# Reordered SBUF overlay of the CIN and deep phases, with deep transposes, gathers and the phase handover rescheduled

A Trainium2 kernel in raw Bass, reviewed for correctness before it was run.

## The reference

~~~python
import numpy as np
import jax
import jax.numpy as jnp
def _softmax(x, axis=-1):
    return jax.nn.softmax(x, axis=axis)
def _gelu(x):
    return jax.nn.gelu(x, approximate=True)
def _silu(x):
    return jax.nn.silu(x)
def _sigmoid(x):
    return jax.nn.sigmoid(x)
def _layernorm(x, axis=-1, eps=1e-05):
    m = jnp.mean(x, axis=axis, keepdims=True)
    v = jnp.var(x, axis=axis, keepdims=True)
    return (x - m) / jnp.sqrt(v + eps)
def _scatter_add(tgt, idx, src, axis=0):
    return tgt.at[idx].add(src)
def _segment_sum(src, seg, n):
    return jax.ops.segment_sum(src, seg, n)
kernel_name = 'mk_rec_standalone_d1_rec_r8_aa93ec'
def setup_inputs(seed: int=0):
    np.random.seed(seed)
    _w = jnp.asarray
    def _rec_inputs():
        import jax
        import jax.numpy as jnp
        _rk = jax.random.key(seed)
        r_dense = -0.000171701 + 0.999137 * jax.random.normal(jax.random.fold_in(_rk, 1), (2048, 13), jnp.float32)
        r_sparse = jnp.stack([jax.random.randint(jax.random.fold_in(jax.random.fold_in(_rk, 2), 0), (2048,), 0, 9998, jnp.int32), jax.random.randint(jax.random.fold_in(jax.random.fold_in(_rk, 2), 1), (2048,), 2, 1250, jnp.int32), jax.random.randint(jax.random.fold_in(jax.random.fold_in(_rk, 2), 2), (2048,), 9, 9998, jnp.int32), jax.random.randint(jax.random.fold_in(jax.random.fold_in(_rk, 2), 3), (2048,), 2, 9995, jnp.int32), jax.random.randint(jax.random.fold_in(jax.random.fold_in(_rk, 2), 4), (2048,), 1, 9995, jnp.int32), jax.random.randint(jax.random.fold_in(jax.random.fold_in(_rk, 2), 5), (2048,), 1, 1250, jnp.int32), jax.random.randint(jax.random.fold_in(jax.random.fold_in(_rk, 2), 6), (2048,), 0, 9999, jnp.int32), jax.random.randint(jax.random.fold_in(jax.random.fold_in(_rk, 2), 7), (2048,), 0, 1250, jnp.int32), jax.random.randint(jax.random.fold_in(jax.random.fold_in(_rk, 2), 8), (2048,), 5, 9997, jnp.int32), jax.random.randint(jax.random.fold_in(jax.random.fold_in(_rk, 2), 9), (2048,), 1, 9999, jnp.int32), jax.random.randint(jax.random.fold_in(jax.random.fold_in(_rk, 2), 10), (2048,), 1, 9995, jnp.int32), jax.random.randint(jax.random.fold_in(jax.random.fold_in(_rk, 2), 11), (2048,), 2, 9997, jnp.int32), jax.random.randint(jax.random.fold_in(jax.random.fold_in(_rk, 2), 12), (2048,), 1, 9999, jnp.int32), jax.random.randint(jax.random.fold_in(jax.random.fold_in(_rk, 2), 13), (2048,), 2, 9995, jnp.int32), jax.random.randint(jax.random.fold_in(jax.random.fold_in(_rk, 2), 14), (2048,), 6, 1250, jnp.int32), jax.random.randint(jax.random.fold_in(jax.random.fold_in(_rk, 2), 15), (2048,), 0, 1250, jnp.int32), jax.random.randint(jax.random.fold_in(jax.random.fold_in(_rk, 2), 16), (2048,), 1, 9997, jnp.int32), jax.random.randint(jax.random.fold_in(jax.random.fold_in(_rk, 2), 17), (2048,), 2, 9996, jnp.int32), jax.random.randint(jax.random.fold_in(jax.random.fold_in(_rk, 2), 18), (2048,), 4, 1250, jnp.int32), jax.random.randint(jax.random.fold_in(jax.random.fold_in(_rk, 2), 19), (2048,), 3, 9993, jnp.int32), jax.random.randint(jax.random.fold_in(jax.random.fold_in(_rk, 2), 20), (2048,), 2, 9993, jnp.int32), jax.random.randint(jax.random.fold_in(jax.random.fold_in(_rk, 2), 21), (2048,), 2, 1250, jnp.int32), jax.random.randint(jax.random.fold_in(jax.random.fold_in(_rk, 2), 22), (2048,), 6, 1250, jnp.int32), jax.random.randint(jax.random.fold_in(jax.random.fold_in(_rk, 2), 23), (2048,), 0, 9999, jnp.int32), jax.random.randint(jax.random.fold_in(jax.random.fold_in(_rk, 2), 24), (2048,), 4, 9999, jnp.int32), jax.random.randint(jax.random.fold_in(jax.random.fold_in(_rk, 2), 25), (2048,), 0, 9999, jnp.int32)], axis=1)
        return (r_dense, r_sparse)
    r_dense, r_sparse = _rec_inputs()
    def _L0_rec_setup():
        import jax, jax.numpy as jnp
        import numpy as np
        B, M, V, E, ND = (512, 26, 1250, 32, 13)
        CIN_LAYERS = (128, 128)
        DEEP = (1024, 512, 256)
        DEEP_IN = M * E + ND
        CIN_CORES = sum((h - h // 2 for h in CIN_LAYERS))
        def _xdeepfm(sparse, dense, tables, lin_sparse_w, lin_dense_w, conv1_w, conv1_b, conv2_w, conv2_b, cin_w, cin_b, W1, b1, W2, b2, W3, b3, deep_w, deep_b, bias):
            feat_idx = jnp.arange(M)
            emb = tables[feat_idx, sparse]
            linear_out = lin_sparse_w[feat_idx, sparse].sum(-1) + dense @ lin_dense_w
            x0 = emb
            xk = emb
            res = []
            for w, bb in ((conv1_w, conv1_b), (conv2_w, conv2_b)):
                h = xk.shape[1]
                hp = jnp.einsum('bhd,bmd->bhmd', xk, x0).reshape(-1, h * M, E)
                xn = jax.nn.sigmoid(jnp.einsum('oi,bid->bod', w, hp) + bb[None, :, None])
                half = xn.shape[1] // 2
                xk = xn[:, :half]
                res.append(xn[:, half:])
            cin_feat = jnp.concatenate(res, axis=1).sum(-1)
            cin_out = (cin_feat @ cin_w + cin_b)[:, 0]
            deep_x = jnp.concatenate([emb.reshape(-1, M * E), dense], axis=-1)
            h1 = jnp.tanh(deep_x @ W1 + b1)
            h2 = jnp.tanh(h1 @ W2 + b2)
            h3 = jnp.tanh(h2 @ W3 + b3)
            deep_out = (h3 @ deep_w + deep_b)[:, 0]
            return linear_out + cin_out + deep_out + bias[0]
        key = jax.random.key(seed)
        ks = jax.random.split(key, 20)
        def n(k, shp, s=0.05):
            return jax.random.normal(k, shp, dtype=jnp.float32) * s
        inp = {}
        inp['sparse'] = jax.random.randint(ks[0], (B, M), 0, V)
        inp['dense'] = jax.random.normal(ks[1], (B, ND), dtype=jnp.float32)
        inp['tables'] = n(ks[2], (M, V, E))
        inp['lin_sparse_w'] = n(ks[3], (M, V))
        inp['lin_dense_w'] = n(ks[4], (ND,))
        inp['conv1_w'] = n(ks[5], (CIN_LAYERS[0], M * M))
        inp['conv1_b'] = jnp.zeros((CIN_LAYERS[0],), jnp.float32)
        inp['conv2_w'] = n(ks[6], (CIN_LAYERS[1], CIN_LAYERS[0] // 2 * M))
        inp['conv2_b'] = jnp.zeros((CIN_LAYERS[1],), jnp.float32)
        inp['cin_w'] = n(ks[7], (CIN_CORES, 1))
        inp['cin_b'] = jnp.zeros((1,), jnp.float32)
        dims = [DEEP_IN] + list(DEEP)
        inp['W1'] = n(ks[8], (dims[0], dims[1]))
        inp['b1'] = jnp.zeros((dims[1],), jnp.float32)
        inp['W2'] = n(ks[9], (dims[1], dims[2]))
        inp['b2'] = jnp.zeros((dims[2],), jnp.float32)
        inp['W3'] = n(ks[10], (dims[2], dims[3]))
        inp['b3'] = jnp.zeros((dims[3],), jnp.float32)
        inp['deep_w'] = n(ks[11], (dims[3], 1))
        inp['deep_b'] = jnp.zeros((1,), jnp.float32)
        inp['bias'] = jnp.zeros((1,), jnp.float32)
        return inp
    _L0_rec_all = _L0_rec_setup()
    _L0_rec_in = {k: v for k, v in _L0_rec_all.items() if k in ('tables', 'lin_sparse_w', 'lin_dense_w', 'conv1_w', 'conv1_b', 'conv2_w', 'conv2_b', 'cin_w', 'cin_b', 'W1', 'b1', 'W2', 'b2', 'W3', 'b3', 'deep_w', 'deep_b', 'bias')}
    del _L0_rec_all
    return {'r_dense': r_dense, 'r_sparse': r_sparse, 'L0_rec_tables': _L0_rec_in['tables'], 'L0_rec_lin_sparse_w': _L0_rec_in['lin_sparse_w'], 'L0_rec_lin_dense_w': _L0_rec_in['lin_dense_w'], 'L0_rec_conv1_w': _L0_rec_in['conv1_w'], 'L0_rec_conv1_b': _L0_rec_in['conv1_b'], 'L0_rec_conv2_w': _L0_rec_in['conv2_w'], 'L0_rec_conv2_b': _L0_rec_in['conv2_b'], 'L0_rec_cin_w': _L0_rec_in['cin_w'], 'L0_rec_cin_b': _L0_rec_in['cin_b'], 'L0_rec_W1': _L0_rec_in['W1'], 'L0_rec_b1': _L0_rec_in['b1'], 'L0_rec_W2': _L0_rec_in['W2'], 'L0_rec_b2': _L0_rec_in['b2'], 'L0_rec_W3': _L0_rec_in['W3'], 'L0_rec_b3': _L0_rec_in['b3'], 'L0_rec_deep_w': _L0_rec_in['deep_w'], 'L0_rec_deep_b': _L0_rec_in['deep_b'], 'L0_rec_bias': _L0_rec_in['bias']}
def reference(r_dense, r_sparse, L0_rec_tables, L0_rec_lin_sparse_w, L0_rec_lin_dense_w, L0_rec_conv1_w, L0_rec_conv1_b, L0_rec_conv2_w, L0_rec_conv2_b, L0_rec_cin_w, L0_rec_cin_b, L0_rec_W1, L0_rec_b1, L0_rec_W2, L0_rec_b2, L0_rec_W3, L0_rec_b3, L0_rec_deep_w, L0_rec_deep_b, L0_rec_bias):
    import jax
    import jax.numpy as jnp
    def _L0_rec_ref(sparse, dense, tables, lin_sparse_w, lin_dense_w, conv1_w, conv1_b, conv2_w, conv2_b, cin_w, cin_b, W1, b1, W2, b2, W3, b3, deep_w, deep_b, bias):
        import jax, jax.numpy as jnp
        import numpy as np
        B, M, V, E, ND = (512, 26, 1250, 32, 13)
        CIN_LAYERS = (128, 128)
        DEEP = (1024, 512, 256)
        DEEP_IN = M * E + ND
        CIN_CORES = sum((h - h // 2 for h in CIN_LAYERS))
        def _xdeepfm(sparse, dense, tables, lin_sparse_w, lin_dense_w, conv1_w, conv1_b, conv2_w, conv2_b, cin_w, cin_b, W1, b1, W2, b2, W3, b3, deep_w, deep_b, bias):
            feat_idx = jnp.arange(M)
            emb = tables[feat_idx, sparse]
            linear_out = lin_sparse_w[feat_idx, sparse].sum(-1) + dense @ lin_dense_w
            x0 = emb
            xk = emb
            res = []
            for w, bb in ((conv1_w, conv1_b), (conv2_w, conv2_b)):
                h = xk.shape[1]
                hp = jnp.einsum('bhd,bmd->bhmd', xk, x0).reshape(-1, h * M, E)
                xn = jax.nn.sigmoid(jnp.einsum('oi,bid->bod', w, hp) + bb[None, :, None])
                half = xn.shape[1] // 2
                xk = xn[:, :half]
                res.append(xn[:, half:])
            cin_feat = jnp.concatenate(res, axis=1).sum(-1)
            cin_out = (cin_feat @ cin_w + cin_b)[:, 0]
            deep_x = jnp.concatenate([emb.reshape(-1, M * E), dense], axis=-1)
            h1 = jnp.tanh(deep_x @ W1 + b1)
            h2 = jnp.tanh(h1 @ W2 + b2)
            h3 = jnp.tanh(h2 @ W3 + b3)
            deep_out = (h3 @ deep_w + deep_b)[:, 0]
            return linear_out + cin_out + deep_out + bias[0]
        return _xdeepfm(sparse, dense, tables, lin_sparse_w, lin_dense_w, conv1_w, conv1_b, conv2_w, conv2_b, cin_w, cin_b, W1, b1, W2, b2, W3, b3, deep_w, deep_b, bias)
    y = _L0_rec_ref(r_sparse, r_dense, L0_rec_tables, L0_rec_lin_sparse_w, L0_rec_lin_dense_w, L0_rec_conv1_w, L0_rec_conv1_b, L0_rec_conv2_w, L0_rec_conv2_b, L0_rec_cin_w, L0_rec_cin_b, L0_rec_W1, L0_rec_b1, L0_rec_W2, L0_rec_b2, L0_rec_W3, L0_rec_b3, L0_rec_deep_w, L0_rec_deep_b, L0_rec_bias)
    return y
_drawn_inputs = setup_inputs
def setup_inputs(seed=0):
    import zlib
    import numpy as np
    out = dict(_drawn_inputs(seed))
    spreads = {'L0_rec_conv1_b': (0.0, 0.408),
     'L0_rec_conv2_b': (0.0, 0.344),
     'L0_rec_b1': (0.0, 0.8),
     'L0_rec_b2': (0.0, 0.8),
     'L0_rec_b3': (0.0, 0.8)}
    factors = {'r_dense': 3.433,
     'L0_rec_tables': 8.0,
     'L0_rec_lin_sparse_w': 4.042,
     'L0_rec_lin_dense_w': 4.359,
     'L0_rec_conv1_w': 8.0,
     'L0_rec_conv2_w': 8.0,
     'L0_rec_W1': 2.692,
     'L0_rec_W3': 3.826,
     'L0_rec_deep_w': 2.855}
    for name, (base, spread) in spreads.items():
        noise = np.random.default_rng([zlib.crc32(name.encode()), seed]).standard_normal(out[name].shape)
        drawn = base * np.exp(spread * noise) if base else spread * noise
        out[name] = jnp.asarray(drawn.astype(out[name].dtype))
    for name, factor in factors.items():
        out[name] = (out[name] * factor).astype(out[name].dtype)
    return out
~~~

## The kernel before

This version passed the check below.

Parts that the change does not touch are left out, as marked.

~~~python
from contextlib import ExitStack
import numpy as np
import concourse.bass as bass
from concourse import mybir
F32 = mybir.dt.float32
BF16 = mybir.dt.bfloat16
F32R = mybir.dt.float32r
I32 = mybir.dt.int32
ALU = mybir.AluOpType
ACT = mybir.ActivationFunctionType
AX_X = mybir.AxisListType.X
P = 128
B, M, V, D, ND = 2048, 26, 1250, 32, 13
ROW = D + 1
TILES = B // P
STEP_D = 8
STEPS = D // STEP_D
COLS = STEP_D * P
CHUNK = 512
H = 64
PARTS = 3
PM = PARTS * M
PAIRS = M // 2
K1 = 3
F1N, F2N, F3N = 1024, 512, 256
KD = 7
DEEP_ROWS = M * ROW + ND
LAST_E = M * ROW - (KD - 1) * P
LAST_K = LAST_E + ND
GROUPS = B // CHUNK
ACCS = [(0, m) for m in range(F1N // P)] + [(1, m) for m in range(F2N // P)] + [(2, m) for m in range(F3N // P)]
LAYER_ROWS = (KD, F1N // P, F2N // P)
HIDDEN = (F1N + F2N) // P
assert len(ACCS) % 2 == 0
HP_SLOTS = 4
K_SLOTS = 3
UNITS = ["A", 0, 1, ("K", 0), 2, ("K", 1), 3, ("K", 2), 4, 5, 6, 7, 8, 9, 10, 11, 12]
UNITS_LAST = [u for u in UNITS if isinstance(u, int)]
BY_DMA = [2, 3, 4, 6, 9, 11]
BY_POOL = [7, 10]
XB_SLOTS = 3
XP_SLOTS = 2
L2_LAG = 4
K_LAG = 6
PROLOGUE_UNITS = 1 + K1
POS_TURN = 13
POS_DEEP = (2, 6)
# ... lines 48 to 70 left out
N_SPREADS = count(is_spread, UNITS, len(UNITS))
N_MULTIPLIED = count(is_multiplied, UNITS, len(UNITS))
def build(nc, table, sparse, dense_t, lin_dense, pair_a, pair_b, w2rows, conv1_b, conv2_b, cin_w,
          scalars, W1, b1, W2, b2, W3, b3, deep_w, sel_first, sel_second, sel_pair, ident_b, ident_f,
          out):
    with ExitStack() as ctx:
        def sb(name, shape, dt=F32):
            return ctx.enter_context(nc.sbuf_tensor(name, shape, dt))
        def pb(name, shape, dt=F32):
            return ctx.enter_context(nc.psum_tensor(name, shape, dt))
        def sem(name):
            return ctx.enter_context(nc.semaphore(name))
# ... lines 83 to 97 left out
        IDX_N = TILES * M
# ... lines 99 to 101 left out
        field_base = at_start(IDX_N, IDX_N, "p (t m) -> p t m", m=M).bitcast(I32)
        wrapped = at_start(IDX_N, 2 * IDX_N, "p (t m) -> p t m", m=M)
        w1a = at_start(K1 * P, 3 * IDX_N, "p (k o) -> p k o", k=K1)
        w1b = at_start(K1 * P, 3 * IDX_N + K1 * P, "p (k o) -> p k o", k=K1)
        cin = ExitStack()
        def sc(name, shape, dt=F32):
            return cin.enter_context(nc.sbuf_tensor(name, shape, dt))
        idx_all = sc("idx_all", [P, TILES, M], I32)
        idx_stage = sc("idx_stage", [P, M], I32)
        idb = sc("idb", [P, P], BF16)
        selA = sc("selA", [PM, P], BF16)
        selK = sc("selK", [PM, K1, P], BF16)
        selJ = sc("selJ", [PM, PAIRS, P], BF16)
        w1s = sc("w1s", [P, K1, P])
        w2s = sc("w2s", [P, PAIRS, H])
        bias1 = sc("bias1", [P, 1])
        bias2 = sc("bias2", [P, 1])
        emb = sc("emb", [P, M, ROW])
        rem = sc("rem", [P, M, D])
        parts = sc("parts", [P, D, PM], BF16)
        x0t = [sc(f"x0t{i}", [PM, COLS], BF16) for i in range(2)]
        first = [sc(f"first{i}", [P, COLS]) for i in range(2)]
        xk = [sc(f"xk{i}", [P, COLS]) for i in range(2)]
        r1 = [sc(f"r1_{i}", [H, COLS]) for i in range(2)]
        r2 = [sc(f"r2_{i}", [P, CHUNK]) for i in range(2)]
        tmp1 = sc("tmp1", [H, P])
        tmp2 = sc("tmp2", [P, P])
        xb = [sc(f"xb{i}", [P, COLS]) for i in range(XB_SLOTS)]
        xp = [sc(f"xp{i}", [P, COLS]) for i in range(XP_SLOTS)]
        hp = [sc(f"hp{i}", [P, COLS]) for i in range(HP_SLOTS)]
        pp = [sc(f"pp{i}", [P, COLS]) for i in range(len(BY_POOL))]
        kp = [sc(f"kp{i}", [P, COLS]) for i in range(K_SLOTS)]
        cin.close()
        w_raw.append(sb("w_raw1", [P, F1N // P, P]))
        w_hi = [sb(f"w_hi{i}", [P, F1N // P, P], F32R) for i in range(2)]
        w_lo = [sb(f"w_lo{i}", [P, F1N // P, P], F32R) for i in range(2)]
        x_hi = sb("x_hi", [P, KD, CHUNK], F32R)
        x_lo = sb("x_lo", [P, KD, CHUNK], F32R)
        h_raw = [sb(f"h_raw{i}", [P, CHUNK]) for i in range(2)]
        h_hi = sb("h_hi", [P, HIDDEN, CHUNK], F32R)
        h_lo = sb("h_lo", [P, HIDDEN, CHUNK], F32R)
        h3 = sb("h3", [P, F3N // P, B])
        rows = nc.dram_tensor("x0_rows", (2, M, COLS), F32, kind="Internal").ap()
        bc = [pb(f"bc{i}", [P, COLS]) for i in range(2)]
        xn = pb("xn", [P, COLS])
        y2 = pb("y2", [P, CHUNK])
        tr = pb("tr", [P, CHUNK])
        tr_b = tr[:, :].bitcast(BF16)
        idx_loaded = sem("idx_loaded")
# ... lines 151 to 209 left out
        def k_slot(sl, k):
            return ((sl + 1) * K1 + k) % K_SLOTS
        def filled_through(per_step, slots, s, sl, slot):
            before = sum(i % slots == slot for i in range(sl * per_step))
            return (s - sl) * (16 * per_step // slots) + 16 * before
        def filled_by(per_step, slots, s, sl, n):
            return (s - sl) * (16 * per_step // slots) + 16 * ((sl * per_step + n) // slots + 1)
        for by, slots in ((BY_DMA, XB_SLOTS), (BY_POOL, XP_SLOTS)):
            assert STEPS * len(by) % slots == 0 and 16 * len(by) % slots == 0
        SPLITS = 4
        GATHER_RUN = -(-M // (2 * len(BY_POOL)))
        GATHERED = 16 * M
        def part(i):
            return parts[:, :, i * M:(i + 1) * M].rearrange("p d m -> p m d")
        def over_tiles(eng, tile):
            tile(0, True, False)
            with eng.Fori(1, TILES - 1) as t:
                tile(t, False, False)
            tile(TILES - 1, False, True)
        N_ACC = len(ACCS)
        def over_groups(eng, group):
# ... lines 231 to 234 left out
        X_AFTER = {F1N // P + i: range(2 * i, min(2 * i + 2, KD)) for i in range(-(-KD // 2))}
# ... lines 236 to 241 left out
        ALL_STEPS = TILES * STEPS
        @block.sync
        def _(sp):
# ... lines 245 to 254 left out
            for dst, src in ((idf[:, :], ident_f),
                             (deep_t[LAST_E:LAST_K, KD - 1, :], dense_t),
                             (bd1[:, :], b1), (bd2[:, :], b2), (bd3[:, :], b3)):
                sp.dma_start(dst, src).then_inc(deep_loaded, 16)
            for dst, src in ((wdo[:, :], deep_w),
                             (cw1[0:H, :], cin_w[0:H, :]), (cw2[0:H, :], cin_w[H:2 * H, :]),
# ... lines 261 to 270 left out
            def write_rows(s, sl):
                sp.wait_ge(first_copied, s + 1)
                hold()
                sp.dma_start(rows[sl % 2, :, :], first[sl % 2][0:M, :]).then_inc(rows_written, 16)
            def spread_rows(sl, unit):
                return rows[sl % 2, 2 * unit:2 * unit + 2, :].unsqueeze(1).to_broadcast([2, H, COLS])
            def fill(s, sl, by, n, is_first):
                if by == BY_DMA:
                    slot = (sl * len(BY_DMA) + n) % XB_SLOTS
                    if n >= XB_SLOTS:
                        units = UNITS_LAST if is_final(s) else UNITS
                        sp.wait_ge(multiplied, multiplied_by(s, units.index(BY_DMA[n - XB_SLOTS]), units))
                        hold()
                    elif not is_first:
                        sp.wait_ge(multiplied, multiplied_by(s - 1, UNITS.index(BY_DMA[n - XB_SLOTS])))
                        hold()
                    sp.dma_start(xb[slot][:, :], spread_rows(sl, BY_DMA[n])).then_inc(filled[slot], 16)
                else:
                    slot = (sl * len(BY_POOL) + n) % XP_SLOTS
                    if not is_first:
                        sp.wait_ge(pool_multiplied, s * len(BY_POOL) + (n - XP_SLOTS + 1))
                        hold()
                    sp.dma_start(xp[slot][:, :], spread_rows(sl, BY_POOL[n])).then_inc(filled_p[slot], 16)
            fills = []
            for by, slots in ((BY_DMA, XB_SLOTS), (BY_POOL, XP_SLOTS)):
# ... lines 296 to 300 left out
            write_rows(0, 0)
            sp.wait_ge(rows_written, 16)
            for _, ahead, by, n in fills:
                if ahead:
                    fill(0, 0, by, n, True)
            def tile(t, is_first, is_last):
                for sl in range(STEPS):
                    s = t * STEPS + sl
                    final = is_last and sl == STEPS - 1
                    if not final:
                        if not (is_first and sl == 0):
                            for i in range(XB_SLOTS):
                                sp.wait_ge(filled[i], filled_through(len(BY_DMA), XB_SLOTS, s, sl, i))
                                hold()
                            for i in range(XP_SLOTS):
                                sp.wait_ge(filled_p[i], filled_through(len(BY_POOL), XP_SLOTS, s, sl, i))
                                hold()
                        write_rows(s + 1, sl + 1)
                    written = False
                    for _, ahead, by, n in fills:
                        if ahead and not written and not final:
                            sp.wait_ge(rows_written, s * 16 + 32)
                            hold()
                            written = True
                        if not ahead:
                            fill(s, sl, by, n, False)
                        elif not final:
                            fill(s + 1, sl + 1, by, n, False)
            over_tiles(sp, tile)
            sp.wait_ge(contracted, ALL_STEPS * PAIRS)
            sp.wait_ge(y2_read, ALL_STEPS)
            sp.wait_ge(r1_added, TILES * (STEPS - 1))
            sp.wait_ge(r2_added, TILES * (STEPS - 1))
            load_weights(1)
            def deep_group(g, is_first, is_last):
                for a in range(N_ACC):
                    if not (is_last and a + 2 >= N_ACC):
                        sp.wait_ge(w_low, g * N_ACC + (a + 1))
                        hold()
                        load_weights((a + 2) % N_ACC)
            over_groups(sp, deep_group)
            sp.wait_ge(row_ready, GROUPS)
# ... lines 343 to 346 left out
        def _(pool):
            nc.gpsimd.iota(field_base, [[0, TILES], [V, M]], base=0, channel_multiplier=0).then_inc(iota_done, 1)
            def hold():
                pool.sem_inc(pool_held, 1)
            def stage(t):
                hold()
                nc.gpsimd.tensor_copy(idx_stage[:, :], idx_all[:, bass.ds(t, 1), :].rearrange("p a m -> p (a m)")).then_inc(idx_staged, 1)
                pool.wait_ge(idx_staged, t + 1)
                hold()
            def gather(fields):
                for m in fields:
                    nc.gpsimd.indirect_dma_start(
                        out=emb[:, m, :], out_offset=None, in_=table,
                        in_offset=bass.IndirectOffsetOnAxis(ap=idx_stage[:, m:m + 1], axis=0)).then_inc(gathered, 16)
            def split_parts(t):
                pool.wait_ge(split, t * SPLITS + 1)
                nc.gpsimd.tensor_tensor(rem[:, :, :], emb[:, :, 0:D], part(0), ALU.subtract).then_inc(split, 1)
                pool.wait_ge(split, t * SPLITS + 3)
                nc.gpsimd.tensor_tensor(part(2), rem[:, :, :], part(1), ALU.subtract).then_inc(split, 1)
            def multiply(t, sl, n, is_start):
                s = t * STEPS + sl
                slot = (sl * len(BY_POOL) + n) % XP_SLOTS
                if n == 0:
                    pool.wait_ge(xn_read, s + 1)
                pool.wait_ge(filled_p[slot], filled_by(len(BY_POOL), XP_SLOTS, s, sl, n))
                if not is_start:
                    pool.wait_ge(contracted, contracted_by(s - 1, UNITS.index(BY_POOL[n])))
                nc.gpsimd.tensor_tensor(pp[n][:, :], xp[slot][:, :], xk[sl % 2][:, :], ALU.mult).then_inc(pool_multiplied, 1)
            pool.wait_ge(idx_step, 4)
            stage(0)
            gather(range(M))
            def tile(t, is_first, is_last):
                if not is_last:
                    pool.wait_ge(split, t * SPLITS + SPLITS)
                    pool.wait_ge(deep_turned, t * 2 + 2)
                    pool.wait_ge(lin_done, t + 1)
                    stage(t + 1)
                for n in range(2 * len(BY_POOL)):
                    if not is_last:
                        gather(range(n * GATHER_RUN, min(M, (n + 1) * GATHER_RUN)))
                    multiply(t, n // len(BY_POOL), n % len(BY_POOL), is_first and n < len(BY_POOL))
                if not is_last:
                    split_parts(t + 1)
                for sl in (2, 3):
                    for n in range(len(BY_POOL)):
                        multiply(t, sl, n, False)
            over_tiles(pool, tile)
        @block.vector
        def _(dve):
# ... lines 396 to 399 left out
            dve.wait_ge(idx_step, 2)
            nc.vector.tensor_scalar(wrapped, wrapped, 0.0, float(V - 1), ALU.max, ALU.min).then_inc(idx_step, 1)
            dve.wait_ge(idx_step, 3)
            dve.wait_ge(iota_done, 1)
# ... lines 404 to 408 left out
            dve.wait_ge(gathered, GATHERED)
            nc.vector.tensor_copy(part(0), emb[:, :, 0:D]).then_inc(split, 1)
            dve.wait_ge(split, 1)
            nc.vector.tensor_tensor(rem[:, :, :], emb[:, :, 0:D], part(0), ALU.subtract).then_inc(split, 1)
            dve.wait_ge(split, 2)
            nc.vector.tensor_copy(part(1), rem[:, :, :]).then_inc(split, 1)
            dve.wait_ge(split, 3)
            nc.vector.tensor_tensor(part(2), rem[:, :, :], part(1), ALU.subtract).then_inc(split, 1)
            def sum_linear(t):
                dve.wait_ge(gathered, t * GATHERED + GATHERED)
                nc.vector.tensor_reduce(lin_sum[:, bass.ds(t, 1)], emb[:, :, D], AX_X, ALU.add).then_inc(lin_done, 1)
            sum_linear(0)
            def k_product(s, sl, k, spread_count, slot, is_early):
# ... lines 422 to 424 left out
                if not is_early:
                    dve.wait_ge(k_contracted, k_by(s, k) - K_SLOTS)
                nc.vector.tensor_tensor(kp[k_slot(sl, k)][:, :], bc[slot][:, :], first[(sl + 1) % 2][:, :], ALU.mult).then_inc(k_made, 1)
            for k in range(K1):
                k_product(-1, -1, k, 2 + k, (1 + k) % 2, k < K_SLOTS)
            def reduce_r1(t, sl):
                s = t * STEPS + sl
                dve.wait_ge(xn_read, s + 1)
                if sl > 0:
                    if sl > 1 or not isinstance(t, int) or t > 0:
                        dve.wait_ge(r1_added, t * (STEPS - 1) + (sl - 1))
                    dst = tmp1[:, :]
                else:
                    dst = sum1[0:H, bass.ds(t * P, P)]
                nc.vector.tensor_reduce(dst, r1[sl % 2][:, :].rearrange("p (q b) -> p b q", b=P), AX_X, ALU.add).then_inc(r1_reduced, 1)
            def add_r1(t, sl):
                dve.wait_ge(r1_reduced, t * STEPS + (sl + 1))
                acc = sum1[0:H, bass.ds(t * P, P)]
                nc.vector.tensor_tensor(acc, acc, tmp1[:, :], ALU.add).then_inc(r1_added, 1)
            def reduce_r2(t, sl):
                s = t * STEPS + sl
                dve.wait_ge(y2_read, s + 1)
                if sl > 0:
                    if sl > 1 or not isinstance(t, int) or t > 0:
                        dve.wait_ge(r2_added, t * (STEPS - 1) + (sl - 1))
                    dst = tmp2[:, :]
                else:
                    dst = sum2[:, bass.ds(t * P, P)]
                nc.vector.tensor_reduce(dst, r2[sl % 2][:, :].rearrange("p (q b) -> p b q", b=P), AX_X, ALU.add).then_inc(r2_reduced, 1)
            def add_r2(t, sl):
                dve.wait_ge(r2_reduced, t * STEPS + (sl + 1))
                acc = sum2[:, bass.ds(t * P, P)]
                nc.vector.tensor_tensor(acc, acc, tmp2[:, :], ALU.add).then_inc(r2_added, 1)
            def tile(t, is_first, is_last):
                for sl in range(STEPS):
                    s = t * STEPS + sl
# ... lines 461 to 463 left out
                    for pos, unit in enumerate(units):
                        if is_k(unit):
                            k_product(s, sl, unit[1], spread_by(s, pos), bc_slot(sl, units, pos), False)
                        elif is_multiplied(unit):
# ... lines 468 to 472 left out
                            else:
                                n = BY_DMA.index(unit)
                                xb_slot = (sl * len(BY_DMA) + n) % XB_SLOTS
                                x = xb[xb_slot]
                                dve.wait_ge(filled[xb_slot], filled_by(len(BY_DMA), XB_SLOTS, s, sl, n))
                            mine = [u for u in units if is_multiplied(u)]
                            at = mine.index(unit)
                            if at >= HP_SLOTS:
                                dve.wait_ge(contracted, contracted_by(s, units.index(mine[at - HP_SLOTS]), units))
                            elif not start:
                                dve.wait_ge(contracted, contracted_by(s - 1, UNITS.index(mine[at - HP_SLOTS])))
                            nc.vector.tensor_tensor(hp[hp_slot(sl, units, pos)][:, :], x[:, :], xk[sl % 2][:, :], ALU.mult).then_inc(multiplied, 1)
                        if unit == 1:
                            reduce_r1(t, sl)
                        if unit == 4 and sl:
                            add_r1(t, sl)
                        if unit == 6 and not start:
                            reduce_r2(*before)
                        if unit == 8 and not start and before[1]:
                            add_r2(*before)
                        if unit == 5 and sl == STEPS - 1 and not is_last:
                            sum_linear(t + 1)
            over_tiles(dve, tile)
            reduce_r2(TILES - 1, STEPS - 1)
            add_r2(TILES - 1, STEPS - 1)
            def lower_x(g, k):
                dve.wait_ge(x_high, g * KD + (k + 1))
                rows = x_tile(k)
                nc.vector.tensor_tensor(x_lo[rows, k, :], deep_t[rows, k, bass.ds(g * CHUNK, CHUNK)], x_hi[rows, k, :],
                                        ALU.subtract).then_inc(x_low, 1)
            def lower_w(g, a):
                dve.wait_ge(w_high, g * N_ACC + (a + 1))
                ks = slice(0, LAYER_ROWS[ACCS[a % N_ACC][0]])
                nc.vector.tensor_tensor(w_lo[a % 2][:, ks, :], w_raw[a % 2][:, ks, :], w_hi[a % 2][:, ks, :],
                                        ALU.subtract).then_inc(w_low, 1)
            lower_w(0, 0)
            for k in range(KD):
                lower_x(0, k)
            def deep_group(g, is_first, is_last):
                for a in range(N_ACC):
                    if not (is_last and a == N_ACC - 1):
                        lower_w(g, a + 1)
                    if a < HIDDEN:
                        dve.wait_ge(h_high, g * HIDDEN + (a + 1))
                        nc.vector.tensor_tensor(h_lo[:, a, :], h_raw[a % 2][:, :], h_hi[:, a, :], ALU.subtract).then_inc(h_low, 1)
                    if a in X_AFTER and not is_last:
                        for k in X_AFTER[a]:
                            lower_x(g + 1, k)
            over_groups(dve, deep_group)
        @block.tensor
        def _(pe):
            def turn_x0(sl):
                for q in range(STEP_D):
                    last = nc.tensor.transpose(tr_b[0:PM, q * P:(q + 1) * P], parts[:, sl * STEP_D + q, :], idb[:, :])
                last.then_inc(x0t_turned, 1)
            def turn_deep(half):
                numbers = emb[:, :, :].rearrange("p m e -> p (m e)")
                for i, k in enumerate((range(4), range(4, KD))[half]):
                    n = min(P, M * ROW - k * P)
                    last = nc.tensor.transpose(tr[0:n, i * P:(i + 1) * P], numbers[:, k * P:k * P + n], idf[:, :])
                last.then_inc(deep_turned, 1)
            def broadcast(unit, slot, sl):
                x = x0t[sl % 2] if is_l2(unit) else x0t[(sl + 1) % 2]
# ... lines 536 to 539 left out
                last.then_inc(spread, 1)
            def contract_k(s, sl, k, is_first):
                if k == 0 and not is_first:
                    pe.wait_ge(xn_read, s + 1)
                pe.wait_ge(k_made, k_by(s, k))
                for c in range(2):
                    cols = slice(c * CHUNK, (c + 1) * CHUNK)
                    last = nc.tensor.matmul(xn[:, cols], w1s[:, k, :], kp[k_slot(sl, k)][:, cols],
                                            start=(k == 0), stop=(k == K1 - 1))
                last.then_inc(k_contracted, 1)
            def contract(s, sl, pos, units, is_start):
                unit = units[pos]
                if unit == 0 and not is_start:
                    pe.wait_ge(y2_read, s)
                if unit in BY_POOL:
                    n = BY_POOL.index(unit)
                    pe.wait_ge(pool_multiplied, s * len(BY_POOL) + (n + 1))
                    src = pp[n]
                else:
# ... lines 559 to 564 left out
            pe.wait_ge(sel_loaded, SEL_LOADED)
            pe.wait_ge(split, SPLITS)
            turn_x0(0)
            pe.wait_ge(x0t_copied, 1)
            broadcast("A", 0, -1)
            broadcast(("K", 0), 1, -1)
            turn_x0(1)
            pe.wait_ge(first_copied, 1)
            broadcast(("K", 1), 0, -1)
            pe.wait_ge(k_made, 1)
            broadcast(("K", 2), 1, -1)
            pe.wait_ge(w1_step, 1)
            for k in range(K1):
                contract_k(-1, -1, k, True)
            pe.wait_ge(deep_loaded, DEEP_LOADED)
            pe.wait_ge(x0t_copied, 2)
            turn_deep(0)
            pe.wait_ge(deep_copied, 1)
            turn_deep(1)
            pe.wait_ge(w2_loaded, W2_LOADED)
            def tile(t, is_first, is_last):
                for sl in range(STEPS):
                    s = t * STEPS + sl
                    start = is_first and sl == 0
                    final = is_last and sl == STEPS - 1
                    units = UNITS_LAST if final else UNITS
                    for pos, unit in enumerate(units):
                        if pos == 0:
                            pe.wait_ge(x0t_copied, s + (1 if final else 2))
                        if is_spread(unit):
                            mine = [q for q in range(len(units)) if is_spread(units[q])]
# ... lines 596 to 598 left out
                            if at < 2 and start:
                                pe.wait_ge(k_made, K1 - 1 + at)
                            elif of == "A":
                                pe.wait_ge(first_copied, ss + 2)
                            elif is_k(of):
                                pe.wait_ge(k_made, k_by(ss, of[1]))
                            else:
                                pe.wait_ge(multiplied, multiplied_by(ss, q, us))
                            broadcast(unit, bc_slot(sl, units, pos), sl)
                        if sl == STEPS - 1 and not is_last and pos in POS_DEEP:
                            half = POS_DEEP.index(pos)
                            if half:
                                pe.wait_ge(deep_copied, t * 2 + 3)
                            turn_deep(half)
                        if pos == POS_TURN and not (is_last and sl >= 2):
                            if sl == STEPS - 1 or (is_first and sl == 0):
                                pe.wait_ge(deep_copied, t * 2 + (4 if sl else 2))
                            if sl == 2:
                                pe.wait_ge(split, t * SPLITS + 2 * SPLITS)
                            turn_x0((sl + 2) % STEPS)
                        if pos >= K_LAG and is_k(units[pos - K_LAG]):
                            contract_k(s, sl, units[pos - K_LAG][1], False)
                        if pos >= L2_LAG and is_l2(units[pos - L2_LAG]):
                            contract(s, sl, pos - L2_LAG, units, start)
# ... lines 623 to 627 left out
            over_tiles(pe, tile)
            def deep_group(g, is_first, is_last):
                for a, (layer, m) in enumerate(ACCS):
                    pe.wait_ge(w_high, g * N_ACC + (a + 1))
# ... lines 632 to 635 left out
                    for k in range(rows):
                        part = x_tile(k) if layer == 0 else slice(0, P)
                        if layer == 0:
                            hi, lo, at = x_hi, x_lo, k
                            if m == 0:
                                pe.wait_ge(x_high, g * KD + (k + 1))
                                pe.wait_ge(x_low, g * KD + (k + 1))
                        else:
                            hi, lo, at = h_hi, h_lo, (layer - 1) * (F1N // P) + k
# ... lines 645 to 650 left out
                    last.then_inc(acc_ready, 1)
            pe.wait_ge(multiplied, ALL_STEPS * N_MULTIPLIED)
            over_groups(pe, deep_group)
            pe.wait_ge(end_loaded, END_LOADED)
            pe.wait_ge(xn_read, ALL_STEPS)
            pe.wait_ge(r1_reduced, ALL_STEPS)
            pe.wait_ge(r1_added, TILES * (STEPS - 1))
            pe.wait_ge(r2_added, TILES * (STEPS - 1))
            pe.wait_ge(lin_done, TILES)
            terms = [(cw1[:, :], sum1[:, :]), (cw2[:, :], sum2[:, :])]
            terms += [(wdo[:, k:k + 1], h3[:, k, :]) for k in range(F3N // P)]
            for n, (w, x) in enumerate(terms):
                if n == 2:
                    pe.wait_ge(act_done, GROUPS * N_ACC)
                for g in range(GROUPS):
                    nc.tensor.matmul(xn[32 * g:32 * g + 1, 0:CHUNK], w, x[:, g * CHUNK:(g + 1) * CHUNK],
                                     start=(n == 0), stop=False, skip_group_check=True)
            for c in range(CHUNK // P):
                for g in range(GROUPS):
                    t = g * (CHUNK // P) + c
                    last = nc.tensor.matmul(xn[32 * g:32 * g + 1, c * P:(c + 1) * P], lin_sum[:, t:t + 1], idf[:, :],
                                            start=False, stop=True, skip_group_check=True)
            last.then_inc(out_ready, 1)
        @block.scalar
        def _(act):
            act.wait_ge(w1_loaded, W1_LOADED)
            def copy_x0(s, sl):
                act.wait_ge(x0t_turned, s + 1)
                nc.scalar.activation(x0t[sl % 2][:, :], tr_b[0:PM, :], ACT.Copy).then_inc(x0t_copied, 1)
            def copy_deep(t, half):
                act.wait_ge(deep_turned, t * 2 + (half + 1))
                cols = bass.ds(t * P, P)
                if half == 0:
                    nc.scalar.activation(deep_t[:, 0:4, cols], tr[:, :].rearrange("p (k b) -> p k b", b=P),
                                         ACT.Copy).then_inc(deep_copied, 1)
                else:
                    nc.scalar.activation(deep_t[:, 4:6, cols], tr[:, 0:2 * P].rearrange("p (k b) -> p k b", b=P), ACT.Copy)
                    nc.scalar.activation(deep_t[0:LAST_E, 6, cols], tr[0:LAST_E, 2 * P:3 * P],
                                         ACT.Copy).then_inc(deep_copied, 1)
            def read_xn(slot):
                nc.scalar.activation(xk[slot][0:H, :], xn[0:H, :], ACT.Sigmoid, bias=bias1[0:H, :])
                nc.scalar.activation(xk[slot][H:P, :], xn[0:H, :], ACT.Sigmoid, bias=bias1[0:H, :])
                nc.scalar.activation(r1[slot][:, :], xn[H:P, :], ACT.Sigmoid, bias=bias1[H:P, :]).then_inc(xn_read, 1)
            def read_y2(s, slot, is_early):
                act.wait_ge(contracted, s * PAIRS + PAIRS)
                if not is_early:
                    act.wait_ge(r2_reduced, s - 1)
                nc.scalar.activation(r2[slot][:, :], y2[:, :], ACT.Sigmoid, bias=bias2[:, :]).then_inc(y2_read, 1)
            copy_x0(0, 0)
            act.wait_ge(spread, 1)
            nc.scalar.activation(first[0][:, :], bc[0][:, :], ACT.Copy).then_inc(first_copied, 1)
            copy_x0(1, 1)
            act.wait_ge(k_contracted, K1)
            read_xn(0)
            copy_deep(0, 0)
            copy_deep(0, 1)
            act.wait_ge(w2_loaded, W2_LOADED)
            def tile(t, is_first, is_last):
                for sl in range(STEPS):
                    s = t * STEPS + sl
                    start = is_first and sl == 0
                    final = is_last and sl == STEPS - 1
                    if not final:
                        pos = UNITS.index("A")
                        act.wait_ge(spread, spread_by(s, pos))
                        if not start:
                            act.wait_ge(k_made, s * K1)
                            act.wait_ge(rows_written, s * 16)
                        nc.scalar.activation(first[(sl + 1) % 2][:, :], bc[bc_slot(sl, UNITS, pos)][:, :],
                                             ACT.Copy).then_inc(first_copied, 1)
                    if not start:
                        read_y2(s - 1, (sl + 1) % 2, is_first and sl <= 2)
                    if final:
                        continue
                    if sl == STEPS - 1:
                        copy_deep(t + 1, 0)
                        copy_deep(t + 1, 1)
                    if sl == 2 and not is_last:
                        act.wait_ge(gathered, t * GATHERED + 2 * GATHERED)
                        act.wait_ge(x0t_turned, t * STEPS + STEPS)
                        nc.scalar.activation(part(0), emb[:, :, 0:D], ACT.Copy).then_inc(split, 1)
                        act.wait_ge(split, t * SPLITS + (SPLITS + 2))
                        nc.scalar.activation(part(1), rem[:, :, :], ACT.Copy).then_inc(split, 1)
                    if not (is_last and sl >= 2):
                        act.wait_ge(spread, s * N_SPREADS + (PROLOGUE_UNITS + N_SPREADS))
                        copy_x0(s + 2, sl + 2)
                    act.wait_ge(k_contracted, k_by(s, K1 - 1))
                    if not start:
                        act.wait_ge(multiplied, s * N_MULTIPLIED)
                        act.wait_ge(pool_multiplied, s * len(BY_POOL))
                        act.wait_ge(r1_reduced, s)
                    read_xn((sl + 1) % 2)
            over_tiles(act, tile)
            read_y2(ALL_STEPS - 1, (ALL_STEPS - 1) % 2, False)
            act.wait_ge(deep_loaded, DEEP_LOADED)
            act.wait_ge(r1_added, TILES * (STEPS - 1))
            act.wait_ge(r2_added, TILES * (STEPS - 1))
            def upper_x(g, k):
                rows = x_tile(k)
                nc.scalar.activation(x_hi[rows, k, :], deep_t[rows, k, bass.ds(g * CHUNK, CHUNK)],
                                     ACT.Copy).then_inc(x_high, 1)
            def upper_w(g, a):
                act.wait_ge(w_loaded[a % 2], weights_by(g, a))
                ks = slice(0, LAYER_ROWS[ACCS[a % N_ACC][0]])
                nc.scalar.activation(w_hi[a % 2][:, ks, :], w_raw[a % 2][:, ks, :], ACT.Copy).then_inc(w_high, 1)
            upper_w(0, 0)
            for k in range(KD):
                upper_x(0, k)
            def deep_group(g, is_first, is_last):
                for a, (layer, m) in enumerate(ACCS):
                    base = g * N_ACC
                    if not (is_last and a == N_ACC - 1):
                        if not (is_first and a == 0):
                            act.wait_ge(acc_ready, base + a)
                        upper_w(g, a + 1)
                    act.wait_ge(acc_ready, base + (a + 1))
                    bias = (bd1, bd2, bd3)[layer][:, m:m + 1]
                    if a >= HIDDEN:
                        nc.scalar.activation(h3[:, m, bass.ds(g * CHUNK, CHUNK)], bc[a % 2][:, 0:CHUNK], ACT.Tanh,
                                             bias=bias).then_inc(act_done, 1)
                    else:
                        if not (is_first and a < 2):
                            act.wait_ge(h_low, g * HIDDEN + (a - 1))
                        nc.scalar.activation(h_raw[a % 2][:, :], bc[a % 2][:, 0:CHUNK], ACT.Tanh, bias=bias).then_inc(act_done, 1)
                        act.wait_ge(act_done, base + (a + 1))
                        nc.scalar.activation(h_hi[:, a, :], h_raw[a % 2][:, :], ACT.Copy).then_inc(h_high, 1)
# ... lines 777 to 782 left out
            for g in range(GROUPS):
                r = slice(32 * g, 32 * g + 1)
                nc.scalar.activation(orow[r, :], xn[r, 0:CHUNK], ACT.Identity, bias=bias_out[r, :]).then_inc(row_ready, 1)
def kernel(r_dense, r_sparse, L0_rec_tables, L0_rec_lin_sparse_w, L0_rec_lin_dense_w, L0_rec_conv1_w,
           L0_rec_conv1_b, L0_rec_conv2_w, L0_rec_conv2_b, L0_rec_cin_w, L0_rec_cin_b, L0_rec_W1, L0_rec_b1,
# ... lines 788 to 818 left out
    ins = {
# ... lines 820 to 822 left out
        "scalars": np.tile(np.concatenate([f(L0_rec_cin_b), f(L0_rec_deep_b), f(L0_rec_bias)]), (P, 1)),
# ... lines 824 to 831 left out
    for name, a in ins.items():
        a = np.ascontiguousarray(a)
        arrays[name] = a
        args.append(nc.dram_tensor(name, a.shape, _mybir.dt.from_np(a.dtype), kind="ExternalInput").ap())
    args.append(nc.dram_tensor("result", (B,), _mybir.dt.float32, kind="ExternalOutput").ap())
# ... lines 837 to 840 left out
~~~

## The change

The change shortens the start-up and the handover between the CIN phase and the deep MLP. The temporary CIN tensors are reordered so that the buffers which die early lie under `x_hi`, `x_lo` and `w_raw1`. The split of the deep input and the second weight load can then begin before the last `read_y2` and its reductions. The first tile's deep transposes move from the prologue into step 0, the first tile's next-tile gathers start after two Pool products, and an early Sigmoid on a single column pulls the table load forward.

~~~diff
--- before.py
+++ after.py
@@ -107,37 +107,37 @@
         def sc(name, shape, dt=F32):
             return cin.enter_context(nc.sbuf_tensor(name, shape, dt))
         idx_all = sc("idx_all", [P, TILES, M], I32)
         idx_stage = sc("idx_stage", [P, M], I32)
+        emb = sc("emb", [P, M, ROW])
+        rem = sc("rem", [P, M, D])
+        parts = sc("parts", [P, D, PM], BF16)
+        first = [sc(f"first{i}", [P, COLS]) for i in range(2)]
+        kp = [sc(f"kp{i}", [P, COLS]) for i in range(K_SLOTS)]
         idb = sc("idb", [P, P], BF16)
         selA = sc("selA", [PM, P], BF16)
         selK = sc("selK", [PM, K1, P], BF16)
         selJ = sc("selJ", [PM, PAIRS, P], BF16)
         w1s = sc("w1s", [P, K1, P])
         w2s = sc("w2s", [P, PAIRS, H])
         bias1 = sc("bias1", [P, 1])
         bias2 = sc("bias2", [P, 1])
-        emb = sc("emb", [P, M, ROW])
-        rem = sc("rem", [P, M, D])
-        parts = sc("parts", [P, D, PM], BF16)
+        xb = [sc(f"xb{i}", [P, COLS]) for i in range(XB_SLOTS)]
+        xp = [sc(f"xp{i}", [P, COLS]) for i in range(XP_SLOTS)]
+        pp = [sc(f"pp{i}", [P, COLS]) for i in range(len(BY_POOL))]
+        hp = [sc(f"hp{i}", [P, COLS]) for i in range(HP_SLOTS)]
         x0t = [sc(f"x0t{i}", [PM, COLS], BF16) for i in range(2)]
-        first = [sc(f"first{i}", [P, COLS]) for i in range(2)]
         xk = [sc(f"xk{i}", [P, COLS]) for i in range(2)]
         r1 = [sc(f"r1_{i}", [H, COLS]) for i in range(2)]
         r2 = [sc(f"r2_{i}", [P, CHUNK]) for i in range(2)]
         tmp1 = sc("tmp1", [H, P])
         tmp2 = sc("tmp2", [P, P])
-        xb = [sc(f"xb{i}", [P, COLS]) for i in range(XB_SLOTS)]
-        xp = [sc(f"xp{i}", [P, COLS]) for i in range(XP_SLOTS)]
-        hp = [sc(f"hp{i}", [P, COLS]) for i in range(HP_SLOTS)]
-        pp = [sc(f"pp{i}", [P, COLS]) for i in range(len(BY_POOL))]
-        kp = [sc(f"kp{i}", [P, COLS]) for i in range(K_SLOTS)]
         cin.close()
+        x_hi = sb("x_hi", [P, KD, CHUNK], F32R)
+        x_lo = sb("x_lo", [P, KD, CHUNK], F32R)
         w_raw.append(sb("w_raw1", [P, F1N // P, P]))
         w_hi = [sb(f"w_hi{i}", [P, F1N // P, P], F32R) for i in range(2)]
         w_lo = [sb(f"w_lo{i}", [P, F1N // P, P], F32R) for i in range(2)]
-        x_hi = sb("x_hi", [P, KD, CHUNK], F32R)
-        x_lo = sb("x_lo", [P, KD, CHUNK], F32R)
         h_raw = [sb(f"h_raw{i}", [P, CHUNK]) for i in range(2)]
         h_hi = sb("h_hi", [P, HIDDEN, CHUNK], F32R)
         h_lo = sb("h_lo", [P, HIDDEN, CHUNK], F32R)
         h3 = sb("h3", [P, F3N // P, B])
@@ -216,9 +216,8 @@
             return (s - sl) * (16 * per_step // slots) + 16 * ((sl * per_step + n) // slots + 1)
         for by, slots in ((BY_DMA, XB_SLOTS), (BY_POOL, XP_SLOTS)):
             assert STEPS * len(by) % slots == 0 and 16 * len(by) % slots == 0
         SPLITS = 4
-        GATHER_RUN = -(-M // (2 * len(BY_POOL)))
         GATHERED = 16 * M
         def part(i):
             return parts[:, :, i * M:(i + 1) * M].rearrange("p d m -> p m d")
         def over_tiles(eng, tile):
@@ -327,11 +326,8 @@
                         elif not final:
                             fill(s + 1, sl + 1, by, n, False)
             over_tiles(sp, tile)
             sp.wait_ge(contracted, ALL_STEPS * PAIRS)
-            sp.wait_ge(y2_read, ALL_STEPS)
-            sp.wait_ge(r1_added, TILES * (STEPS - 1))
-            sp.wait_ge(r2_added, TILES * (STEPS - 1))
             load_weights(1)
             def deep_group(g, is_first, is_last):
                 for a in range(N_ACC):
                     if not (is_last and a + 2 >= N_ACC):
@@ -375,16 +371,18 @@
             pool.wait_ge(idx_step, 4)
             stage(0)
             gather(range(M))
             def tile(t, is_first, is_last):
-                if not is_last:
-                    pool.wait_ge(split, t * SPLITS + SPLITS)
-                    pool.wait_ge(deep_turned, t * 2 + 2)
-                    pool.wait_ge(lin_done, t + 1)
-                    stage(t + 1)
+                early = len(BY_POOL) if is_first else 0
+                run = -(-M // (2 * len(BY_POOL) - early))
                 for n in range(2 * len(BY_POOL)):
-                    if not is_last:
-                        gather(range(n * GATHER_RUN, min(M, (n + 1) * GATHER_RUN)))
+                    if n == early and not is_last:
+                        pool.wait_ge(split, t * SPLITS + SPLITS)
+                        pool.wait_ge(deep_turned, t * 2 + 2)
+                        pool.wait_ge(lin_done, t + 1)
+                        stage(t + 1)
+                    if n >= early and not is_last:
+                        gather(range((n - early) * run, min(M, (n - early + 1) * run)))
                     multiply(t, n // len(BY_POOL), n % len(BY_POOL), is_first and n < len(BY_POOL))
                 if not is_last:
                     split_parts(t + 1)
                 for sl in (2, 3):
@@ -492,10 +490,8 @@
                             add_r2(*before)
                         if unit == 5 and sl == STEPS - 1 and not is_last:
                             sum_linear(t + 1)
             over_tiles(dve, tile)
-            reduce_r2(TILES - 1, STEPS - 1)
-            add_r2(TILES - 1, STEPS - 1)
             def lower_x(g, k):
                 dve.wait_ge(x_high, g * KD + (k + 1))
                 rows = x_tile(k)
                 nc.vector.tensor_tensor(x_lo[rows, k, :], deep_t[rows, k, bass.ds(g * CHUNK, CHUNK)], x_hi[rows, k, :],
@@ -504,11 +500,13 @@
                 dve.wait_ge(w_high, g * N_ACC + (a + 1))
                 ks = slice(0, LAYER_ROWS[ACCS[a % N_ACC][0]])
                 nc.vector.tensor_tensor(w_lo[a % 2][:, ks, :], w_raw[a % 2][:, ks, :], w_hi[a % 2][:, ks, :],
                                         ALU.subtract).then_inc(w_low, 1)
-            lower_w(0, 0)
             for k in range(KD):
                 lower_x(0, k)
+            lower_w(0, 0)
+            reduce_r2(TILES - 1, STEPS - 1)
+            add_r2(TILES - 1, STEPS - 1)
             def deep_group(g, is_first, is_last):
                 for a in range(N_ACC):
                     if not (is_last and a == N_ACC - 1):
                         lower_w(g, a + 1)
@@ -576,12 +574,8 @@
             pe.wait_ge(w1_step, 1)
             for k in range(K1):
                 contract_k(-1, -1, k, True)
             pe.wait_ge(deep_loaded, DEEP_LOADED)
-            pe.wait_ge(x0t_copied, 2)
-            turn_deep(0)
-            pe.wait_ge(deep_copied, 1)
-            turn_deep(1)
             pe.wait_ge(w2_loaded, W2_LOADED)
             def tile(t, is_first, is_last):
                 for sl in range(STEPS):
                     s = t * STEPS + sl
@@ -604,12 +598,12 @@
                                 pe.wait_ge(k_made, k_by(ss, of[1]))
                             else:
                                 pe.wait_ge(multiplied, multiplied_by(ss, q, us))
                             broadcast(unit, bc_slot(sl, units, pos), sl)
-                        if sl == STEPS - 1 and not is_last and pos in POS_DEEP:
+                        if pos in POS_DEEP and (start or (sl == STEPS - 1 and not is_last)):
                             half = POS_DEEP.index(pos)
                             if half:
-                                pe.wait_ge(deep_copied, t * 2 + 3)
+                                pe.wait_ge(deep_copied, 1 if start else t * 2 + 3)
                             turn_deep(half)
                         if pos == POS_TURN and not (is_last and sl >= 2):
                             if sl == STEPS - 1 or (is_first and sl == 0):
                                 pe.wait_ge(deep_copied, t * 2 + (4 if sl else 2))
@@ -673,8 +667,9 @@
             last.then_inc(out_ready, 1)
         @block.scalar
         def _(act):
             act.wait_ge(w1_loaded, W1_LOADED)
+            nc.scalar.activation(xk[0][:, 0:1], bias1[:, :], ACT.Sigmoid)
             def copy_x0(s, sl):
                 act.wait_ge(x0t_turned, s + 1)
                 nc.scalar.activation(x0t[sl % 2][:, :], tr_b[0:PM, :], ACT.Copy).then_inc(x0t_copied, 1)
             def copy_deep(t, half):
@@ -701,10 +696,8 @@
             nc.scalar.activation(first[0][:, :], bc[0][:, :], ACT.Copy).then_inc(first_copied, 1)
             copy_x0(1, 1)
             act.wait_ge(k_contracted, K1)
             read_xn(0)
-            copy_deep(0, 0)
-            copy_deep(0, 1)
             act.wait_ge(w2_loaded, W2_LOADED)
             def tile(t, is_first, is_last):
                 for sl in range(STEPS):
                     s = t * STEPS + sl
@@ -721,11 +714,11 @@
                     if not start:
                         read_y2(s - 1, (sl + 1) % 2, is_first and sl <= 2)
                     if final:
                         continue
-                    if sl == STEPS - 1:
-                        copy_deep(t + 1, 0)
-                        copy_deep(t + 1, 1)
+                    if start or sl == STEPS - 1:
+                        copy_deep(0 if start else t + 1, 0)
+                        copy_deep(0 if start else t + 1, 1)
                     if sl == 2 and not is_last:
                         act.wait_ge(gathered, t * GATHERED + 2 * GATHERED)
                         act.wait_ge(x0t_turned, t * STEPS + STEPS)
                         nc.scalar.activation(part(0), emb[:, :, 0:D], ACT.Copy).then_inc(split, 1)
@@ -740,23 +733,23 @@
                         act.wait_ge(pool_multiplied, s * len(BY_POOL))
                         act.wait_ge(r1_reduced, s)
                     read_xn((sl + 1) % 2)
             over_tiles(act, tile)
-            read_y2(ALL_STEPS - 1, (ALL_STEPS - 1) % 2, False)
-            act.wait_ge(deep_loaded, DEEP_LOADED)
-            act.wait_ge(r1_added, TILES * (STEPS - 1))
-            act.wait_ge(r2_added, TILES * (STEPS - 1))
             def upper_x(g, k):
                 rows = x_tile(k)
                 nc.scalar.activation(x_hi[rows, k, :], deep_t[rows, k, bass.ds(g * CHUNK, CHUNK)],
                                      ACT.Copy).then_inc(x_high, 1)
             def upper_w(g, a):
                 act.wait_ge(w_loaded[a % 2], weights_by(g, a))
                 ks = slice(0, LAYER_ROWS[ACCS[a % N_ACC][0]])
                 nc.scalar.activation(w_hi[a % 2][:, ks, :], w_raw[a % 2][:, ks, :], ACT.Copy).then_inc(w_high, 1)
-            upper_w(0, 0)
+            act.wait_ge(deep_loaded, DEEP_LOADED)
+            act.wait_ge(k_contracted, ALL_STEPS * K1)
+            act.wait_ge(rows_written, ALL_STEPS * 16)
             for k in range(KD):
                 upper_x(0, k)
+            read_y2(ALL_STEPS - 1, (ALL_STEPS - 1) % 2, False)
+            upper_w(0, 0)
             def deep_group(g, is_first, is_last):
                 for a, (layer, m) in enumerate(ACCS):
                     base = g * N_ACC
                     if not (is_last and a == N_ACC - 1):
~~~

## The check

The check is the build for the chip, then a run in the instruction-level simulator with its race detector on. The run must end, and the outputs must be finite and agree with the reference within bounds. The ways it can end:

A. it passes
B. a data race: two accesses to the same memory (SBUF, PSUM or DRAM) that nothing orders, a PSUM bank conflict among them
C. a semaphore race: a wait that different increments can meet, or an increment or clear that is not ordered with a wait and can change what the wait sees
D. deadlock or hang: instructions wait on each other for ever, whether the build finds the cycle, the simulator stops, or the run times out
E. NaN or inf turns up in an output or on the way
F. wrong values: finite, but they differ from the reference by more than the check allows
G. a read of memory that was never written or still holds another tile's data, or an access out of bounds
H. the build refuses the kernel: no space, an operand or instruction that the hardware rules do not allow, or a check of the builder such as low-precision accumulation
I. the chip stops the program with an error

## The review, before the run

**Overlay (greatest risk).** Byte offsets per partition, ignoring small padding, in the new CIN order:
- `emb`, `rem`, `parts` end near 13.5K; `first` runs to 21.7K and `kp` to 34.0K.
- The selectors, `w1s`, `w2s` and the biases end near 43.5K.
- `xb` ends at 55.8K, `xp`/`pp` at 72.2K, `hp` at 88.5K, `x0t` at 92.6K, `xk` at 100.8K, `r1` at 109.0K, and `r2`/`tmp` at 114.1K.

The deep tensors fall as follows:
- `x_hi` 0–14336 covers the index tensors, `emb`, `rem`, `parts` and the head of `first0`.
- `x_lo` to 28672 covers `first`, `kp0` and part of `kp1`.
- `w_raw1` to 32768 covers `kp1` and `kp2`.
- `w_hi` to 40960 covers the tail of `kp2`, the selectors, `w1s` and the head of `w2s`.
- `w_lo` to 49152 covers `w2s`, both biases, `xb0` and part of `xb1`.
- `h_raw` and `h_hi` to 77824 cover `xb`, `xp`, `pp` and part of `hp`.
- `h_lo` to 102400 covers `hp`, `x0t`, `xk` and the head of `r1_0`.
- `h3` covers `r1`, `r2`, `tmp1` and `tmp2`.

**`upper_x` before the last `read_y2`.** It waits for `k_contracted` at `ALL_STEPS * K1` = 192. The increments are 3 in the prologue plus 63×3, which is exactly 192, so every `kp` read and every DVE read of `first` is done. `rows_written` reaches 64×16 = 1024: one prologue write plus 63. That closes the DMA reads of `first`. The last `turn_x0`, `turn_deep`, `sum_linear(15)` and Pool split all precede the last tile's last K products through PE or DVE order. ACT itself waited for all 16 tiles' gathers.

**`x_lo`.** DVE waits `x_high`, so it inherits both of ACT's waits.

**`load_weights(1)`.** SP now waits only for `contracted`. The bytes are only `kp`, read by PE earlier in program order. Dropping `y2_read`, `r1_added` and `r2_added` there is sound.

**`w_hi0`, `w_lo0`.** `upper_w(0, 0)` follows `read_y2`, which waits `contracted` at 64×13, so `selJ` and `w2s` are free. `w_lo0` covers `bias2`, but DVE waits `w_high`, which comes after `read_y2` in ACT order. The kernel already relies on that order: only the last activation of `read_xn` increments.

**`r1`, `r2`, `tmp` against `h_lo` and `h3`.** This is the place that deserves the least trust, because ACT no longer waits `r1_added` or `r2_added`. `reduce_r2` and `add_r2` precede `lower_w(0, 1)` on DVE. ACT writes `h3` only after `acc_ready` ≥ 13, which should need later `w_low` values (that PE wait is in omitted lines). `h_lo` is written by DVE itself, behind `h_high`.

**Handover deadlock.** `read_y2(63)` needs `r2_reduced` ≥ 62, and the tile loop already supplies 63. The late `reduce_r2` needs `y2_read` 64 and `r2_added` 47, both available. There is no cycle.

**Deep transposes in step 0.**
- Position 0 waits `x0t_copied` ≥ 2, so `tr` is free before position 2.
- Position 6 waits `deep_copied` ≥ 1, and position 13 waits ≥ 2.
- ACT copies `first[1]` before `copy_deep(0, 0)`, so PE's `first_copied` wait at position 2 is met.
- Totals of `deep_turned` and `deep_copied` stay at two per tile. `idf` is covered by the retained `deep_loaded` wait.

**Pool.**
- In tile 0, `early` = 2 and `run` = 13, giving fields 0–12 and 13–25. Other tiles use `run` = 7: 0–6, 7–13, 14–20, 21–25. All 26 are gathered once.
- Waits on `split`, `deep_turned` and `lin_done` still precede `stage` and every overwrite of `emb`.
- The two early products need only `xn_read` ≥ 1 and their fills. PE reaches position 6 without any Pool product; the first contraction of unit 7 is at position 15. There is no cycle.
- ACT's `gathered` wait at `sl == 2` comes after both runs are issued.

**Warm-up Sigmoid.** It reads `bias1` after `w1_loaded`. The load line is omitted, but ACT has no other use for that wait. Its write to `xk[0]` is ordered before `read_xn(0)` through `x0t_copied`, PE and `spread`. The default bias on a non-Copy function is new here, with a small risk.

**Space and numerics.** The deep overlay is still the larger one at 118784 bytes, so the footprint is unchanged. The arithmetic is unchanged.

Chances: A 88%, B 5%, C 1%, D 2%, E 0.5%, F 1%, G 1.5%, H 1%, I 0%.

Forecast: A

## The result

The version passed the check.

## Which parts matter

Each of these was run through the same check:

- the change without its part at lines 508 to 583 (from `lower_w(0, 0)`) of the kernel before: deadlocked ("DeadlockException: Deadlock detected! / simulate(): machine quiescent with 18 timeline(s) still parked — deadlock: /   core 0 I-1247: parked on SemWait { wait: SyncWait { sync_type: semaphore, id: 122, ant_name: Some("spread"), wait_mode: sem_ge_imm, wait_value: Some(6), wait_reg: None }, receive_overhead_ns: 7 }")
- the change without its part at lines 725 to 759 (from `if sl == STEPS - 1:`) of the kernel before: deadlocked ("DeadlockException: Deadlock detected! / simulate(): machine quiescent with 35 timeline(s) still parked — deadlock: /   core 0 I-1264: parked on SemWait { wait: SyncWait { sync_type: semaphore, id: 122, ant_name: Some("spread"), wait_mode: sem_ge_imm, wait_value: Some(10), wait_reg: None }, receive_overhead_ns: 11 }")

## Why

**Deep transposes in step 0: the two left-out runs decide.** PE now runs `turn_deep` at positions 2 and 6 of step 0. ACT runs `copy_deep(0 if start else t + 1, 0)` in the same step. The two sides must move together.

The part from `lower_w(0, 0)` also holds PE's removed prologue. With it left out, PE stands before its tile loop at `pe.wait_ge(deep_copied, 1)`. The prologue has issued four spreads: "A" and three K units. ACT's first `copy_deep` stands later, inside its tile loop, behind `act.wait_ge(spread, spread_by(s, pos))` for "A". That would be the fifth spread, which PE issues only after its prologue. So PE waits for ACT, and ACT waits for PE.

The printed waiter wants `spread` at 6. By the unit order that is unit 0, so it fits a DVE product caught behind the cycle. The line names no engine.

With the part from `if sl == STEPS - 1:` left out, ACT has no copy for tile 0. PE spreads A, 0, 1, K0 and K1 at positions 0, 1, 2, 3 and 5, bringing the count to 9. It then stands at position 6 on `deep_copied` 1, which ACT never gives. K2, at position 7, would be the tenth spread, and the printed wait is for 10.

In the full change the counts close:
- ACT copies `first[1]` before `copy_deep`, which meets PE's `first_copied` wait at position 2.
- `deep_copied` reaches 1 for position 6 and 2 for position 13.
- Later tiles keep `t * 2 + 3` and `t * 2 + 4`.

**Early `upper_x` and the overlay.** With tensors packed in code order, `x_hi` and `x_lo` lie over the index tensors, `emb`, `rem`, `parts`, `first`, `kp0` and part of `kp1`.
- `k_contracted` reaches 3 + 63×3 = 192, the value waited for.
- `rows_written` reaches 64×16, also the value waited for.
- DVE inherits both through `x_high`.

In the old order `x_hi` would have covered `x0t`, which PE still spreads from in the last step. `x_lo` would have covered `xk`, which Pool still reads. By reading, moving `upper_x` up without the reorder would have raced (not run).

**Second weight load.** `w_raw1` now covers only `kp1` and `kp2`. PE's last read of them precedes the last `contracted`, so that one wait is enough.

**Handover order.** `r2_added` reaches 47 in the loop, and the 48th increment is the last `add_r2`. DVE now places it after `lower_x`, which waits on `x_high`. Had ACT kept `act.wait_ge(r2_added, TILES * (STEPS - 1))` before `upper_x`, ACT would wait for DVE and DVE for ACT. The second left-out variant holds that pair too, but it stopped earlier, so this cycle was not reached. `read_y2` itself needs only `r2_reduced` 62, and the loop gives 63.

**`w_lo0` over `bias2`.** `upper_w(0, 0)` follows `read_y2` on ACT, and `lower_w(0, 0)` waits on `w_high`.

**Pool.** During tile 0 the next tile's fields are gathered 13 + 13, during tiles 1 to 14 they are gathered 7 + 7 + 7 + 5, and the last tile gathers none. The two early products wait on nothing that needs tile 1's gathers. PE first needs a Pool product at position 15.

**Not settled.** No run isolates the overlay, the new ACT waits, the shorter SP wait, the Pool split or the early Sigmoid. By reading, ACT's last `read_xn` seems to wait for the same `k_contracted` count already, so that new wait may be a restatement. The order that protects `r2`, `tmp1` and `tmp2` from `h3` can be read without the omitted PE lines: in group 0, before the `h3` writes, ACT waits at `act.wait_ge(h_low, g * HIDDEN + (a - 1))`, and DVE raises `h_low` only after the last `add_r2` in its program order. No run isolates it.

## On a chip

The pass leaves open how the chip treats the places that lean on one engine's order, such as `bias2` being free once `upper_w` has raised `w_high`. The Trainium skill's TensorE page calls ScalarE's queue strict FIFO, which supports this, but no chip run is shown. Whether the early Sigmoid saves a table load's time also rests on nothing shown.

## The review in hindsight

The review was right. Two steps carried it. One was the offset table for the new overlay, with the count "3 in the prologue plus 63×3, which is exactly 192". The other was the step-0 check that "ACT copies `first[1]` before `copy_deep(0, 0)`, so PE's `first_copied` wait at position 2 is met". The runs with a part left out hang when PE keeps its old prologue turns, or when ACT has no copy for tile 0.

One real gap: it says that `h_raw` and `h_hi` "cover `xb`, `xp`, `pp` and part of `hp`" and gives no order for them. The code has one. PE's `contract` waits on `pool_multiplied`, its deep phase waits for every `multiplied`, and ACT writes `h_raw` only after `acc_ready`.

On `r1`, `r2` and `tmp`, it looked to a PE wait in omitted lines, but the printed `act.wait_ge(h_low, g * HIDDEN + (a - 1))` already orders ACT's `h3` writes after DVE's last `add_r2`.

## What to carry to other kernels

When a producer and its consumer on another engine both move from a prologue into a loop, place each one's waits in code order and check that neither now stands behind something the other issues later. Here an incomplete move on one side hung the kernel, once before PE's tile loop and once in PE's step 0. A parked wait's value, counted against the unit order, gives a point that the signalling engine had not reached; the printed waiter may be only a bystander to the cycle.
